# A change to a kernel

A Trainium2 kernel in raw Bass. Each change is traced through the code before it is run; then its result is given, and at the end why.

## The inputs

From the reference program:

~~~python
kernel_name = 'mk_decoder_postln_d1_seqx_r4_c090d8'
~~~

The reference program's inputs, by name, type and shape:

~~~text
x: float32 [4, 512, 512]
ctx_2048: float32 [4, 64, 512]
L0_attn_Wq: float32 [512, 512]
L0_attn_Wk: float32 [512, 512]
L0_attn_Wv: float32 [512, 512]
L0_attn_Wo: float32 [512, 512]
L0_xattn_ln_w: float32 [512]
L0_xattn_ln_b: float32 [512]
L0_xattn_wq: float32 [2048, 512]
L0_xattn_wq_scale: float32 []
L0_xattn_q_in_scale: float32 [512]
L0_xattn_wqx: float32 [2048, 512]
L0_xattn_wqx_scale: float32 []
L0_xattn_qx_in_scale: float32 [512]
L0_xattn_wk: float32 [1024, 512]
L0_xattn_wk_scale: float32 []
L0_xattn_k_in_scale: float32 [512]
L0_xattn_wv: float32 [1024, 512]
L0_xattn_wv_scale: float32 []
L0_xattn_v_in_scale: float32 [512]
L0_xattn_w_kv_x: float32 [2048, 512]
L0_xattn_qln_w: float32 [128]
L0_xattn_qln_b: float32 [128]
L0_xattn_kln_w: float32 [128]
L0_xattn_kln_b: float32 [128]
L0_xattn_qxln_w: float32 [128]
L0_xattn_qxln_b: float32 [128]
L0_xattn_kxln_w: float32 [128]
L0_xattn_kxln_b: float32 [128]
L0_xattn_wproj: float32 [512, 4096]
L0_xattn_proj_w_scale: float32 []
L0_xattn_proj_in_scale: float32 []
L0_xattn_proj_smooth: float32 [4096]
L0_ffn_w_gate_up: float32 [4096, 512]
L0_ffn_w_down: float32 [512, 2048]
~~~

## The kernel

This version passes the check below. Parts that the changes do not touch are left out, as marked.

~~~python
from contextlib import ExitStack
import concourse.bass as bass
from concourse import mybir
F32 = mybir.dt.float32
F16 = mybir.dt.float16
BF16 = mybir.dt.bfloat16
U16 = mybir.dt.uint16
ALU = mybir.AluOpType
ACT = mybir.ActivationFunctionType
AX = mybir.AxisListType
RADD = bass.bass_isa.ReduceOp.add
RMAX = bass.bass_isa.ReduceOp.max
P = 128
NB = 4
S = 512
D = 512
KT = D // P
ST = S // P
NG = 8
SC = 64
F = 2048
FT = F // P
EPS = 1e-5
# ... lines 24 to 27 left out
Q, QX, K, V = range(4)
WPART = ((Q,), (QX,), (K, V))
WCOL = {Q: 0, QX: 256, K: 512, V: 640}
# ... lines 31 to 33 left out
KVPART = ((0,), (1, 2), (3,), ())
# ... lines 35 to 37 left out
    def do(self, ins):
        ins.then_inc(self.sem, 1)
        self.n += 1
    def sync(self):
        self.eng.wait_ge(self.sem, self.base + self.n)
def build(nc, a, out):
    ctx = ExitStack()
    with ctx:
        def sem(name):
            return ctx.enter_context(nc.semaphore(name))
        def sb(stack, name, shape, dt=F32):
            return stack.enter_context(nc.sbuf_tensor(name, shape, dt))
        bank = [ctx.enter_context(nc.psum_tensor(f"bank{i}", [P, 512], F32)) for i in range(8)]
        S0, S1, T0, T1, OB, P0, P1, MB = bank
        SB_, TB_ = [S0, S1], [T0, T1]
        MBh = MB[:, :].bitcast(BF16)
        x1 = sb(ctx, "x1", [P, NB * ST, D])
# ... lines 55 to 70 left out
        pscale = sb(ctx, "pscale", [P, 1])
        smT = sb(ctx, "smT", [P, NG, 4])
        rsT = sb(ctx, "rsT", [P, NG, 4])
        cst = sb(ctx, "cst", [P, 6, 8])
        CPOW = cst[:, 4, 0:7]
# ... lines 76 to 80 left out
        winv = sb(ctx, "winv", [P, 2])
        bnB = sb(ctx, "bnB", [P, 7, 6])
        mvB = sb(ctx, "mvB", [P, 7, 2])
# ... lines 84 to 89 stand in the diff
        rstd = sb(ctx, "rstd", [P, ST])
        yb0 = sb(ctx, "yb0", [P, D], BF16)
        yb = sb(ctx, "yb", [P, 2, D], BF16)
        ymag = sb(ctx, "ymag", [P, D], BF16)
        yck = sb(ctx, "yck", [P, 2, D], BF16)
        ysum = sb(ctx, "ysum", [P, D], BF16)
# ... lines 96 to 98 left out
        Wq, Wk, Wv, Wo = (sb(stA, f"W{c}", [P, KT, D]) for c in "qkvo")
        xT = sb(stA, "xT", [P, 2, KT, S])
        qm = sb(stA, "qm", [P, ST, D])
        kA = sb(stA, "kA", [P, ST, D])
        vT = sb(stA, "vT", [P, KT, S])
        pA = sb(stA, "pA", [P, KT, D])
        xn = sb(stA, "xn", [P, ST, D])
# ... lines 106 to 110 left out
        stB = ExitStack()
        wst = sb(stB, "wst", [P, 2, KT, 256])
        whq = sb(stB, "whq", [P, 2, KT, 512], F16)
        wlq = sb(stB, "wlq", [P, 2, KT, 512], F16)
        whk = sb(stB, "whk", [P, KT, 256], F16)
        wlk = sb(stB, "wlk", [P, KT, 256], F16)
        wpst = sb(stB, "wpst", [P, 4, D])
# ... lines 118 to 124 stand in the diff
        kxr = sb(stB, "kxr", [P, P])
        VB = sb(stB, "VB", [P, 4, 256])
        kxn = sb(stB, "kxn", [P, P])
        qT = sb(stB, "qT", [P, 4, S])
        kT = sb(stB, "kT", [P, S])
        kxT = sb(stB, "kxT", [P, P])
        pr = sb(stB, "pr", [P, 2, S])
        prT = sb(stB, "prT", [P, 2, ST, 2, P])
        px = sb(stB, "px", [P, ST, 2, SC])
        pxT = sb(stB, "pxT", [P, ST, P])
        nmx = sb(stB, "nmx", [P, ST, 2])
        su = sb(stB, "su", [P, ST, 4])
        ri = sb(stB, "ri", [P, 2])
        xmx = sb(stB, "xmx", [P, ST, 2])
        rix = sb(stB, "rix", [P, ST, 2])
        cq = sb(stB, "cq", [P, 2, D], BF16)
        wa = sb(stB, "wa", [P, (W1 + W2)])
        stB.close()
# ... lines 143 to 149 left out
        xib = sb(stC, "xib", [P, D], BF16)
        xiT = sb(stC, "xiT", [P, 2, KT, P], BF16)
        hs = sb(stC, "hs", [P, 2, D])
# ... lines 153 to 156 left out
        yo = sb(stC, "yo", [P, 2, D])
# ... lines 158 to 165 left out
        names = """small_loaded x_loaded w_loadedq w_loadedk w_loadedv w_loadedo ctx_loaded
            wkx_loaded wpst_loaded
            ident_set insc_ready hlq_ready insc_max smax_ready gain_ready
            dve_own pool_own
            qA_made kA_made sA_made vA_made mA_made yA_made xA_turned
            qA_out kA_out pA_exp vA_out mA_out xA_out
# ... lines 172 to 178 stand in the diff
            xi_added xi_made xit_made xit_out gu_made silu_done h_made hr_added hb_ready ht_made ht_out dn_made y_ready
            varX_ready varY_ready rstdX_ready rstdY_ready yo_ready""".split()
# ... lines 181 to 186 left out
        TT = NB * NG
# ... lines 188 to 191 left out
        def split_weights(g, c, k):
            if c in (K, V):
                lo = WCOL[c] - WCOL[K]
                return whk[:, k, lo:lo + P], wlk[:, k, lo:lo + P]
            lo = WCOL[c]
            return whq[:, g % 2, k, lo:lo + 256], wlq[:, g % 2, k, lo:lo + 256]
        def staged(part, c, k):
            lo = WCOL[c] - WCOL[WPART[part % 3][0]]
            return wst[:, part % 2, k, lo:lo + WIDE[c]]
# ... lines 201 to 203 left out
        def _(sp):
            def load_xT(b, slot):
                sp.dma_start(xT[:, slot], a["xT"][b].rearrange("(k p) n -> p k n", p=P)).then_inc(xt_loaded[slot], 16)
# ... lines 207 to 213 left out
            for b in range(NB):
                sp.dma_start(x1[:, b * ST:(b + 1) * ST], a["x"][b].rearrange("(t p) n -> p t n", p=P)).then_inc(s["x_loaded"], 16)
# ... lines 216 to 221 left out
            def load_proj(part):
                if part >= 2:
                    sp.wait_ge(s["wl_ready"], 2 * (part - 1))
                lo = WCOL[WPART[part % 3][0]]
                sp.dma_start(wst[:, part % 2], ktile(a["wcat"][part // 3])[:, :, lo:lo + 256]).then_inc(wst_loaded[part % 2], 16)
            def load_context(g):
                if g:
                    sp.wait_ge(s["kvx_made"], 2 * g)
                sp.dma_start(wkx[:], a["wkvx"][g].rearrange("(k p) n -> p k n", p=P)).then_inc(s["wkx_loaded"], 16)
# ... lines 231 to 234 left out
            def copy_vx(u):
                even, odd = (2 * u) % 4, (2 * u + 1) % 4
                sp.wait_ge(s["kvx_out"], u + 1)
# ... lines 238 to 268 left out
            sp.wait_ge(s["proj_q_made"], 4 * TT)
            sp.wait_ge(s["proj_kv_made"], 3 * TT)
# ... lines 271 to 292 left out
        def _(pe):
            mm = nc.tensor.matmul
# ... lines 295 to 306 left out
            def stage_a(b, slot, first):
                pe.wait_ge(xt_loaded[slot], 16 * (b // 2) + 16)
                if first:
                    pe.wait_ge(s["w_loadedq"], 16)
                for i in range(ST):
                    if not first:
                        pe.wait_ge(s["yA_added"], ST * b + (i + 1 - ST))
                    product(bank[i][:], lambda k: xT[:, slot, k, i * P:(i + 1) * P], lambda k: Wq[:, k, :]).then_inc(s["qA_made"], 1)
# ... lines 315 to 318 left out
                for i in range(ST):
                    pe.wait_ge(s["qA_out"], ST * b + i + 1)
                    product(bank[i][:], lambda k: xT[:, slot, k, i * P:(i + 1) * P], lambda k: Wk[:, k, :]).then_inc(s["kA_made"], 1)
# ... lines 322 to 328 left out
                for f in range(KT):
                    product(bank[f][:], lambda k: Wv[:, k, f * P:(f + 1) * P], lambda k: xT[:, slot, k, :]).then_inc(s["vA_made"], 1)
# ... lines 331 to 343 left out
            def project(dst, c, n, j):
                b = n % NB
                for k in range(KT):
                    for m, w in enumerate(split_weights(n // NB, c, k)):
                        ins = mm(dst, XQ[:, c, k, b * S + j * P:b * S + (j + 1) * P], w,
# ... lines 349 to 354 stand in the diff
                    ins = project(P0[:, 256 * i:256 * i + 256], c, n, j)
                ins.then_inc(s["proj_q_made"], 1)
            def proj_kv(n, part):
                if 3 * n + part:
                    pe.wait_ge(s["kv_out"], 3 * n + part)
                if n % NB == 0 and part == 0:
# ... lines 361 to 367 stand in the diff
                        ins = project(P1[:, 256 * i + lo:256 * i + lo + P], c, n, j)
                ins.then_inc(s["proj_kv_made"], 1)
            def kvx(u):
                for k in range(KT):
                    ins = mm(P1[:, 0:256], cT[:, k, (u % 2) * P:(u % 2 + 1) * P], wkx[:, k, :], start=(k == 0), stop=(k == KT - 1))
                ins.then_inc(s["kvx_made"], 1)
            def turn_q(n, j):
                pe.wait_ge(s["nq_ready"], 4 * n + j + 1)
                for h in range(4):
# ... lines 377 to 389 stand in the diff
                n, st = T // ST, T % ST
# ... lines 391 to 399 stand in the diff
                for h in range(2):
                    ins = mm(OB[:, (2 + h) * P:(3 + h) * P], VB[:, n % 4, h * P:(h + 1) * P], pxT[:, st, :], start=True, stop=True)
# ... lines 402 to 409 stand in the diff
            pe.wait_ge(s["xq_ready"], KT * (NB - 1))
            pe.wait_ge(s["ctx_loaded"], 16)
# ... lines 412 to 419 stand in the diff
                if j:
                    if j > 1:
                        pe.wait_ge(s["qt_out"], j - 1)
                    turn_q(0, j - 1)
            pe.wait_ge(s["qt_out"], 3)
            turn_k(0)
            turn_kx(0)
            def pair(g, b, first, last):
                n = 4 * g + b
                nxt = not (last and b == 3)
                for st in range(ST):
                    T = 4 * n + st
                    if st == 0:
                        pe.wait_ge(s["kt_out"], n + 1)
                    for h in range(2):
                        if T:
                            pe.wait_ge(s["exp_done"], 2 * T + (h - 1))
# ... lines 437 to 468 stand in the diff
                            pe.wait_ge(s["pxt_out"], n + 1)
                        elif T:
                            pe.wait_ge(s["pt_out"], 2 * T + (h - 1))
# ... lines 472 to 474 left out
                        if h == 0 and st == 0:
                            pe.wait_ge(s["qt_out"], 4 * n + 3)
                            turn_q(n, 3)
                        if h == 0 and st in (1, 2) and nxt:
                            if st == 1:
                                pe.wait_ge(s["xs_sub"], n + 1)
                            else:
                                pe.wait_ge(s["qt_out"], 4 * n + 4 + 1)
# ... lines 483 to 507 stand in the diff
                            for h in range(2):
                                ins = mm(MB[:, (t * 2 + h) * SC:(t * 2 + h + 1) * SC], qT[:, 2 + h, t * P:(t + 1) * P],
                                         kxT[:, (b % 2) * SC:(b % 2 + 1) * SC], start=True, stop=True)
                        ins.then_inc(s["xs_made"], 1)
# ... lines 512 to 520 stand in the diff
            for g in range(1, NG - 1):
                for b in range(NB):
                    pair(g, b, False, False)
            for b in range(NB):
# ... lines 525 to 531 stand in the diff
            def turn_x(t, par):
                pe.wait_ge(s["xi_made"], t + 1)
                if par or not (isinstance(t, int) and t == 0):
# ... lines 535 to 538 left out
            def gate_up(t, par, first):
                pe.wait_ge(s["xit_out"], t + 1)
                for j in range(4):
                    for half in range(2):
# ... lines 543 to 548 left out
                        col = half * F + j * D
                        for k in range(KT):
                            ins = mm(dst[:], xiT[:, par, k, :], wgu[:, k, col:col + D], start=(k == 0), stop=(k == KT - 1))
# ... lines 552 to 571 left out
            pe.wait_ge(s["acc_done"], LT)
# ... lines 573 to 588 left out
        def _(act):
            act_f = nc.scalar.activation
            def copy(dst, src):
                return act_f(dst, src, ACT.Copy)
            def x_out(b):
                for k in range(KT):
# ... lines 595 to 597 left out
                    act_f(xL[:, k, :], bank[4 + k][:], ACT.Identity, bias=lnc[:, 1, k:k + 1], scale=lnc[:, 0, k:k + 1]).then_inc(s["xA_out"], 1)
            act.wait_ge(s["small_loaded"], 16 * 5)
            for b in range(NB):
                for i in range(ST):
                    act.wait_ge(s["qA_made"], ST * b + i + 1)
                    copy(qm[:, i, :], bank[i][:]).then_inc(s["qA_out"], 1)
                if b:
                    x_out(b - 1)
                for i in range(ST):
                    act.wait_ge(s["kA_made"], ST * b + i + 1)
                    copy(kA[:, i, :], bank[i][:]).then_inc(s["kA_out"], 1)
                for e in range(KT):
                    act.wait_ge(s["maxA_ready"], KT * b + e + 1)
                    act_f(pA[:, e, :], bank[4 + e][:], ACT.Exp, bias=mxA[:, e:e + 1], scale=0.25, accum_out=suA[:, e:e + 1]).then_inc(s["pA_exp"], 1)
                for f in range(KT):
                    act.wait_ge(s["vA_made"], KT * b + f + 1)
                    copy(vT[:, f, :], bank[f][:]).then_inc(s["vA_out"], 1)
                for f in range(KT):
                    act.wait_ge(s["mA_made"], KT * b + f + 1)
                    copy(qm[:, f, :], bank[4 + f][:]).then_inc(s["mA_out"], 1)
            x_out(NB - 1)
            def split_high(part, ks):
                act.wait_ge(wst_loaded[part % 2], 16 * (part // 2) + 16)
                for c in WPART[part % 3]:
                    for k in ks:
                        ins = act_f(split_weights(part // 3, c, k)[0], staged(part, c, k), ACT.Copy, scale=srel[:, c, k:k + 1])
                ins.then_inc(s["wh_ready"], 1)
            def rows_proj(g):
                act.wait_ge(s["wpst_loaded"], 16 * g + 16)
# ... lines 627 to 643 stand in the diff
                for half in range(2):
                    lo = half * SC
                    ins = copy(VB[lo:lo + SC, (2 * u + half) % 4, half * P:(half + 1) * P], P1[lo:lo + SC, P:2 * P])
                ins.then_inc(s["kvx_out"], 1)
            def qt_out(n, j):
                act.wait_ge(s["qt_made"], 4 * n + j + 1)
                for c in range(2):
                    ins = act_f(qT[:, 2 * c:2 * c + 2, j * P:(j + 1) * P], MB[:, c * 256:(c + 1) * 256].rearrange("p (h s) -> p h s", h=2),
                                ACT.Identity, scale=hlq[:, 2 * c:2 * c + 1], bias=hlq[:, 2 * c + 1:2 * c + 2])
                ins.then_inc(s["qt_out"], 1)
            def kt_out(n):
                act.wait_ge(s["kt_made"], n + 1)
                act_f(kT[:, :], MB[:, :], ACT.Identity, scale=hln[:, 2:3], bias=hln[:, 3:4]).then_inc(s["kt_out"], 1)
            def kxt_out(u):
                act.wait_ge(s["kxt_made"], u + 1)
                act_f(kxT[:, :], P1[:, 256:256 + P], ACT.Identity, scale=hln[:, 6:7], bias=hln[:, 7:8]).then_inc(s["kxt_out"], 1)
# ... lines 660 to 662 left out
            for part in range(3):
                split_high(part, (0, 1))
                split_high(part, (2, 3))
# ... lines 666 to 672 stand in the diff
            kxt_out(0)
            act.wait_ge(s["gain_ready"], 1)
            rows_proj(0)
            def sum_abs(g, b, n, first):
# ... lines 677 to 679 left out
                act_f(wa[:, 0:W1], wa[:, 0:W1], ACT.Abs, accum_out=asum[:, b, 0:1])
                act_f(wa[:, W1:W1 + W2], wa[:, W1:W1 + W2], ACT.Abs, accum_out=asum[:, b, 1:2]).then_inc(s["abs_made"], 1)
            def ob_out(T):
# ... lines 683 to 685 left out
                for c in range(4):
                    ins = act_f(yb[:, T % 2, c * P:(c + 1) * P], OB[:, c * P:(c + 1) * P], ACT.Copy, scale=rsT[:, T // 16, c:c + 1])
                ins.then_inc(s["ob_out"], 1)
            def pair(g, b, first, last):
                n = 4 * g + b
# ... lines 691 to 712 stand in the diff
                            act.wait_ge(s["av_made"], T - 1)
                        copy(prT[:, st % 2, :, h, :], TB_[h][:].rearrange("p (t s) -> p t s", t=ST)).then_inc(s["pt_out"], 1)
                        if h == 0 and st == 0:
                            qt_out(n, 3)
                        if h == 0 and st in (1, 2) and nxt:
                            qt_out(n + 1, st - 1)
                        if h == 1 and st == 3 and nxt:
                            qt_out(n + 1, 2)
                    if st == 2:
                        if nxt and b % 2:
                            kxt_out((n + 1) // 2)
# ... lines 724 to 729 left out
                    if st == 0:
                        if nxt and b % 2:
                            kvx_out((n + 1) // 2)
# ... lines 733 to 739 stand in the diff
                for b in range(NB):
                    pair(g, b, False, False)
            for b in range(NB):
                pair(NG - 1, b, False, True)
            LT = 4 * TT
            ob_out(LT - 1)
            NT = NB * ST
            def xt_out(t, par):
                act.wait_ge(s["xit_made"], t + 1)
                copy(xiT[:, par, :, :], MBh[:, 0:512].rearrange("p (c s) -> p c s", c=4)).then_inc(s["xit_out"], 1)
            def xi_out(t, par):
                act.wait_ge(s["xi_added"], t + 1)
                if par or not (isinstance(t, int) and t == 0):
                    act.wait_ge(s["xit_made"], t)
                act_f(xib[:], xi[:], ACT.Copy, bias=-INT_ROUND).then_inc(s["xi_made"], 1)
            def silu(t, par, j, first=False):
# ... lines 756 to 758 left out
                act_f(hs[:, j % 2, :], bank[(2 * j) % 4][:], ACT.Silu, scale=am2[:, par, 0:1]).then_inc(s["silu_done"], 1)
            def hb_out(t, j, first):
# ... lines 761 to 763 left out
                act_f(hb[:, j * D:(j + 1) * D], hi_[:, j * D:(j + 1) * D], ACT.Copy, bias=-INT_ROUND).then_inc(s["hb_ready"], 1)
            def h_out(t, first):
                for u in range(2):
# ... lines 767 to 769 left out
                    copy(hT[:, 8 * u:8 * u + 8, :], bank[4 + u][:, :].bitcast(BF16).rearrange("p (c s) -> p c s", c=8)).then_inc(s["ht_out"], 1)
            for c in range(12):
                act.wait_ge(s["tern_scaled"], c + 1)
                act_f(tern(c), wch[:, c % NCH, :], ACT.Copy, bias=-INT_ROUND).then_inc(s["tern_int"], 1)
# ... lines 774 to 799 left out
        def _(dve):
# ... lines 801 to 840 left out
            v.tensor_scalar(geps[:], gain[:], EPS, None, ALU.mult).then_inc(s["hlq_ready"], 1)
            v.tensor_scalar(rsT[:, :, 0:2], rsT[:, :, 0:2], vgain[:, 0:1], None, ALU.mult).then_inc(s["gain_ready"], 1)
# ... lines 843 to 864 left out
            for b in range(NB):
# ... lines 866 to 868 left out
                for e in range(KT):
# ... lines 870 to 872 left out
                    v.tensor_scalar(mxA[:, e:e + 1], riA[:, e:e + 1], -0.25, None, ALU.mult).then_inc(s["maxA_ready"], 1)
                for e in range(KT):
# ... lines 875 to 877 left out
                    v.tensor_scalar(pA[:, e, :], pA[:, e, :], riA[:, e:e + 1], None, ALU.mult).then_inc(s["pA_scaled"], 1)
# ... lines 879 to 881 left out
                for i in range(ST):
                    dve.wait_ge(s["yA_made"], ST * b + i + 1)
                    v.tensor_tensor(x1[:, b * ST + i, :], bank[i][:], x1[:, b * ST + i, :], ALU.add).then_inc(s["yA_added"], 1)
                dve.wait_ge(s["yA_added"], ST * b + ST)
                ln_rows(lambda t: x1[:, b * ST + t, :], lambda t: x1[:, b * ST + t, :], None, False, 2 * b + 1)
                own.sync()
                ln_rows(lambda t: x1[:, b * ST + t, :], lambda t: xn[:, t, :], s["xn_ready"], True, 2 * b + 2)
            def split_low(part, half):
                dve.wait_ge(s["wh_ready"], 2 * part + half + 1)
                for c in WPART[part % 3]:
                    for k in (2 * half, 2 * half + 1):
                        wh, wl = split_weights(part // 3, c, k)
                        ins = v.scalar_tensor_tensor(out=wl, in0=staged(part, c, k), scalar=srel[:, c, k:k + 1],
# ... lines 895 to 903 stand in the diff
                        dve.wait_ge(s["kv_out"], 3 * n + j + 1)
                    v.bn_stats(bnB[:, 4 + i, :], KV[:, par, t, 0:P])
                    slots.append(4 + i)
                if j == 0 and n % 2 == 0:
                    dve.wait_ge(s["kvx_out"], n // 2 + 1)
                    v.bn_stats(bnB[:, 6, :], kxr[:, :])
                    slots.append(6)
                own.do(v.memset(pad[:], 0.0))
                own.sync()
# ... lines 913 to 928 stand in the diff
                    own.do(v.reciprocal(ri[:, h:h + 1], su[:, st, h:h + 1]))
                    own.sync()
                    v.tensor_scalar(pr[:, h, :], pr[:, h, :], ri[:, h:h + 1], None, ALU.mult).then_inc(s["pr_scaled"], 1)
            def round_terms(T):
                par = T % 2
                dve.wait_ge(s["ob_out"], T + 1)
                own.do(v.tensor_scalar(yb[:, par], yb[:, par], FP8_MAX, -FP8_MAX, ALU.min, ALU.max))
                own.sync()
                own.do(v.tensor_scalar(ymag[:].bitcast(U16), yb[:, par].bitcast(U16), 0x7F80, None, ALU.bitwise_and))
                own.sync()
                own.do(v.tensor_scalar(yck[:, par], ymag[:], FP8_TINY, FP8_ROUND, ALU.max, ALU.mult))
                own.sync()
                own.do(v.tensor_tensor(ysum[:], yb[:, par], yck[:, par], ALU.add))
                own.sync()
                if T >= 2:
                    dve.wait_ge(s["out_made"], T - 1)
# ... lines 945 to 951 stand in the diff
            own.do(v.memset(mvB[:], 0.0))
            own.sync()
            for part in range(3):
                split_low(part, 0)
                split_low(part, 1)
            for j in range(4):
# ... lines 958 to 990 stand in the diff
                        xs = MB[:, :].rearrange("p (t h s) -> p t h s", h=2, t=ST)
                        own.do(v.tensor_reduce(xmx[:, :, :], xs, AX.X, ALU.max))
                        own.sync()
# ... lines 994 to 999 stand in the diff
                        own.do(v.reciprocal(rix[:], su[:, :, 2:4]))
                        own.sync()
# ... lines 1002 to 1009 stand in the diff
                for b in range(NB):
                    pair(g, b, False, False)
            for b in range(NB):
                pair(NG - 1, b, False, True)
            LT = 4 * TT
# ... lines 1015 to 1022 stand in the diff
            own.sync()
            own.do(v.reciprocal(winv[:], wsc[:]))
            own.sync()
            accumulate(LT - 1, 15)
            dve.wait_ge(s["acc_done"], LT)
            NT = NB * ST
            def stats(src, slot, done):
                own.do(v.bn_stats(bnC[:, slot, :], src))
                own.sync()
                v.memset(padC[:], 0.0)
                v.bn_aggr(mvC[:, slot, :], bnC[:, slot, :]).then_inc(done, 1)
            def scales(par, w, wait=None):
                own.do(v.tensor_scalar(am[:, w, 1:2], am[:, w, 0:1], EPS, 1.0 / 127.0, ALU.max, ALU.mult))
                own.sync()
                own.do(v.reciprocal(am2[:, par, 2 + w:3 + w], am[:, w, 1:2]))
                own.do(v.tensor_scalar(am2[:, par, w:w + 1], am[:, w, 1:2], wsc[:, w:w + 1], None, ALU.mult))
                own.sync()
            def x_stats(t):
                stats(x1[:, t, :], 0, s["varX_ready"])
            def x_prepare(t, par):
# ... lines 1043 to 1051 left out
                v.tensor_scalar(xi[:], x1[:, t, :], am2[:, par, 2:3], INT_ROUND, ALU.mult, ALU.add).then_inc(s["xi_added"], 1)
            def h_make(t, par, j):
                dve.wait_ge(s["gu_made"], 8 * t + 2 * j + 2)
                dve.wait_ge(s["silu_done"], 4 * t + j + 1)
                v.scalar_tensor_tensor(out=hh[:, par, j * D:(j + 1) * D], in0=bank[(2 * j + 1) % 4][:], scalar=am2[:, par, 0:1],
                                       in1=hs[:, j % 2, :], op0=ALU.mult, op1=ALU.mult).then_inc(s["h_made"], 1)
# ... lines 1058 to 1062 left out
            def h_round(t, par, j, first):
                if not first:
                    dve.wait_ge(s["hb_ready"], 4 * t + (j - 3))
                v.tensor_scalar(hi_[:, j * D:(j + 1) * D], hh[:, par, j * D:(j + 1) * D], am2[:, par, 3:4], INT_ROUND,
                                ALU.mult, ALU.add).then_inc(s["hr_added"], 1)
            def y_make(t, par):
                dve.wait_ge(s["dn_made"], t + 1)
                v.scalar_tensor_tensor(out=y[:], in0=bank[6][:], scalar=am2[:, par, 1:2], in1=x1[:, t, :],
                                       op0=ALU.mult, op1=ALU.add).then_inc(s["y_ready"], 1)
                dve.wait_ge(s["y_ready"], t + 1)
                stats(y[:], 1, s["varY_ready"])
            def y_out(t, par, stores):
# ... lines 1075 to 1077 left out
                v.tensor_scalar(yo[:, par], y[:], mvC[:, 1, 0:1], rsC[:, 1:2], ALU.subtract, ALU.mult).then_inc(s["yo_ready"], 1)
            def tern_scale(c):
                w = 0 if c < 8 else 1
                dve.wait_ge(chunk_loaded[c % NCH], 16 * (c // NCH + 1))
                v.tensor_scalar(wch[:, c % NCH, :], wch[:, c % NCH, :], winv[:, w:w + 1], INT_ROUND, ALU.mult, ALU.add).then_inc(s["tern_scaled"], 1)
# ... lines 1083 to 1100 left out
            def two_tiles(turn, first, last):
                for par in range(2):
# ... lines 1103 to 1116 left out
                    if not f:
                        stores = turn + (par - 1)
                        y_out(t - 1, 1 - par, None if isinstance(turn, int) and stores == 0 else stores)
                    if not last and not (isinstance(t, int) and t + 3 >= NT):
# ... lines 1121 to 1131 left out
        def _(pool):
            g = nc.gpsimd
            own = Chain(pool, s["pool_own"])
            for m in (identf, identb):
                own.do(g.memset(m[:], 0.0))
            own.sync()
# ... lines 1138 to 1144 stand in the diff
            pool.wait_ge(s["insc_max"], 1)
            g.partition_all_reduce(smax[:], smaxp[:], P, RMAX).then_inc(s["smax_ready"], 1)
            for i in range(2 * NB):
                pool.wait_ge(s["varA_ready"], i + 1)
                own.do(g.tensor_tensor(vE[:], mv[:, :, 1], cst[:, 2, 0:ST], ALU.add))
                own.sync()
                g.tensor_tensor(rstd[:], vE[:], cst[:, 4, 0:ST], ALU.pow).then_inc(s["rstdA_ready"], 1)
# ... lines 1152 to 1159 stand in the diff
                for st in range(ST):
                    T = 4 * n + st
                    if nxt:
# ... lines 1163 to 1179 left out
            def deviation(slot, var, count, done):
# ... lines 1181 to 1183 left out
                g.tensor_tensor(rsC[:, slot:slot + 1], vC[:, slot:slot + 1], cst[:, 4, 0:1], ALU.pow).then_inc(done, 1)
# ... lines 1185 to 1236 left out
~~~

## The check

Each version is built for the chip and then run in the instruction-level simulator with its race detector on. The run must end, and the outputs must be finite and agree with the reference within bounds. A version can fail by a data race, a semaphore race, a deadlock, NaN or inf, wrong values, a read of memory that it has not written, or a refusal by the build. The simulator fills memory that was never written with NaN and refuses most reads of bytes that still belong to an earlier tile. The race detector takes semaphore waits and drains, with what follows from them, as order. Queue order serves between TensorE's matmuls and transposes, except in the row-tile case below; on another engine it does not order a compute instruction's write after an earlier compute instruction's read, whatever the distance. It also counts as data races, when nothing orders them, two engines on one PSUM bank and 32-partition quadrant, reads included; two matmuls from different row tiles of one tiling mode into one bank and quadrant; and two Pool instructions in which different Q7 cores both read or both write the same 16 partitions, the cores being counted from each operand's start partition. A wait on an engine's compute instruction covers its earlier compute instructions. Most reads of SBUF or PSUM bytes last written under another tensor's name are refused, padding included.

## Change 1, to the kernel above

~~~diff
--- before.py
+++ after.py
@@ -84,6 +84,8 @@
         pad = sb(ctx, "pad", [P, 1])
         gvar = sb(ctx, "gvar", [P, 7])
         rdev = sb(ctx, "rdev", [P, 7])
+        nbias = sb(ctx, "nbias", [P, 4])
+        nmean = sb(ctx, "nmean", [P, 4])
         mv = sb(ctx, "mv", [P, ST, 2])
         bnA = sb(ctx, "bnA", [P, ST, 6])
         vE = sb(ctx, "vE", [P, ST])
@@ -118,7 +120,6 @@
         wp = sb(stB, "wp", [P, 4, D], BF16)
         wkx = sb(stB, "wkx", [P, KT, 256])
         cT = sb(stB, "cT", [P, KT, NB * SC])
-        raw = sb(stB, "raw", [P, D])
         nq = sb(stB, "nq", [P, 2, D])
         KV = sb(stB, "KV", [P, 2, ST, 256])
         kn = sb(stB, "kn", [P, ST, P])
@@ -172,7 +173,7 @@
             maxA_ready pA_scaled yA_added varA_ready rstdA_ready xn_ready xq_ready
             scores_made proj_q_made proj_kv_made kvx_made av_made pt_made qt_made kt_made kxt_made
             xs_made pxt_made out_made
-            max_ready exp_done raw_out kv_out kvx_out qt_out kt_out kxt_out ob_out pt_out pxt_out xexp_done
+            max_ready exp_done kn_ready kv_out kvx_out qt_out kt_out kxt_out ob_out pt_out pxt_out xexp_done
             bn_ready stats_ready nq_ready pr_scaled xs_sub px_scaled cq_ready acc_done
             wh_ready wl_ready wp_ready vx_cleared vx_copied
             abs_loaded abs_made abs_added abs_ready absum_ready tern_scaled tern_int tern_made
@@ -349,6 +350,8 @@
                                  start=(k == 0 and m == 0), stop=(k == KT - 1 and m == 1))
                 return ins
             def proj_q(n, j):
+                if 4 * n + j:
+                    pe.wait_ge(s["nq_ready"], 4 * n + j)
                 for i, c in enumerate((Q, QX)):
                     if n % NB == 0 and j == 0:
                         pe.wait_ge(s["wl_ready"], 6 * (n // NB) + 2 * (i + 1))
@@ -361,7 +364,7 @@
                     pe.wait_ge(s["wl_ready"], 6 * (n // NB) + 6)
                 if part == 0:
                     pe.wait_ge(s["kvx_out"], n // 2 + 1)
-                    if n >= 2:
+                    if n:
                         pe.wait_ge(s["kxt_out"], (n - 1) // 2 + 1)
                 for i, j in enumerate(KVPART[part]):
                     for c, lo in ((K, 0), (V, P)):
@@ -377,13 +380,13 @@
                     ins = nc.tensor.transpose(MB[:, h * P:(h + 1) * P], nq[:, j % 2, h * P:(h + 1) * P], identf[:])
                 ins.then_inc(s["qt_made"], 1)
             def turn_k(n):
-                pe.wait_ge(s["nq_ready"], 4 * n + 3)
+                pe.wait_ge(s["kn_ready"], 3 * n + 3)
                 for t in range(ST):
                     ins = nc.tensor.transpose(MB[:, t * P:(t + 1) * P], kn[:, t, :], identf[:])
                 ins.then_inc(s["kt_made"], 1)
             def turn_kx(n):
                 pe.wait_ge(s["ident_set"], 2)
-                pe.wait_ge(s["nq_ready"], 4 * n + 1)
+                pe.wait_ge(s["kn_ready"], 3 * n + 1)
                 pe.wait_ge(s["kv_out"], 3 * n + 3)
                 nc.tensor.transpose(P1[:, 256:256 + P], kxn[:, :], identf[:]).then_inc(s["kxt_made"], 1)
             def av(T):
@@ -391,9 +394,13 @@
                 pe.wait_ge(s["pt_out"], 2 * T + 2)
                 if T:
                     pe.wait_ge(s["ob_out"], T)
+                if T >= 2:
+                    pe.wait_ge(s["acc_done"], T - 1)
                 for t in range(ST):
                     mm(OB[:, 0:2 * P], KV[:, n % 2, t, P:2 * P], prT[:, st % 2, t, :, :].rearrange("p h s -> p (h s)"),
                        start=(t == 0), stop=(t == ST - 1))
+            def av_context(T):
+                n, st = T // ST, T % ST
                 if st == 0:
                     pe.wait_ge(s["pxt_out"], n + 1)
                     pe.wait_ge(s["vx_copied"], 32 * (n // 2) + 32)
@@ -402,8 +409,9 @@
                 ins.then_inc(s["av_made"], 1)
             def project_out(T):
                 pe.wait_ge(s["cq_ready"], T + 1)
+                pe.wait_ge(s["ob_out"], min(T + 2, 4 * TT))
                 for c in range(4):
-                    ins = mm(P0[:, :], cq[:, T % 2, c * P:(c + 1) * P], wp[:, c, :], start=(c == 0), stop=(c == 3))
+                    ins = mm(OB[:, :], cq[:, T % 2, c * P:(c + 1) * P], wp[:, c, :], start=(c == 0), stop=(c == 3))
                 ins.then_inc(s["out_made"], 1)
             pe.wait_ge(s["xA_out"], KT * NB)
             pe.wait_ge(s["yA_added"], ST * NB)
@@ -412,8 +420,6 @@
             pe.wait_ge(s["wkx_loaded"], 16)
             kvx(0)
             for j in range(4):
-                if j:
-                    pe.wait_ge(s["raw_out"], j)
                 if j < 3:
                     proj_kv(0, j)
                 proj_q(0, j)
@@ -437,32 +443,32 @@
                         if h == 0:
                             pe.wait_ge(s["qt_out"], 4 * n + st + 1)
                         mm(SB_[h][:], qT[:, h, st * P:(st + 1) * P], kT[:, :], start=True, stop=True).then_inc(s["scores_made"], 1)
+                    if nxt and st in (1, 2):
+                        proj_kv(n + 1, st)
                     if st == 1:
                         pe.wait_ge(s["px_scaled"], n + 1)
                         pe.wait_ge(s["pt_out"], 2 * T - 1)
                         for t in range(ST):
                             ins = nc.tensor.transpose(T0[:, t * P:(t + 1) * P], px[:, t, :, :].rearrange("p h c -> p (h c)"), identf[:])
                         ins.then_inc(s["pxt_made"], 1)
-                    def next_proj():
-                        if T >= 3:
-                            pe.wait_ge(s["acc_done"], T - 2)
-                        if st < 3:
-                            proj_kv(n + 1, st)
-                        pe.wait_ge(s["raw_out"], 4 * n + 4 + st)
-                        proj_q(n + 1, st)
-                    if nxt and st in (1, 3):
-                        next_proj()
                     if T:
                         av(T - 1)
-                    if nxt and st == 2:
-                        next_proj()
+                    if nxt and st == 1:
+                        proj_q(n + 1, st)
+                    if T:
+                        av_context(T - 1)
+                    if nxt and st > 1:
+                        proj_q(n + 1, st)
+                    if nxt and st == 0 and b % 2 == 0:
+                        proj_kv(n + 1, 0)
+                    if nxt and st == 0 and b % 2:
+                        pe.wait_ge(s["kv_out"], 3 * n + 3)
+                        if b == 3:
+                            pe.wait_ge(s["wkx_loaded"], 16 * g + 32)
+                        kvx((n + 1) // 2)
                     if nxt and st == 3:
                         pe.wait_ge(s["qt_out"], 4 * n + 4 + 2)
                         turn_k(n + 1)
-                    if st == 0 and T >= 2:
-                        pe.wait_ge(s["acc_done"], T - 2)
-                        pe.wait_ge(s["raw_out"], 4 * n + 4)
-                        project_out(T - 2)
                     for h in range(2):
                         pe.wait_ge(s["pr_scaled"], 2 * T + h + 1)
                         if st == 1 and h == 0:
@@ -483,25 +489,14 @@
                             turn_q(n + 1, st - 1)
                     if st == 2 and nxt and b % 2:
                         turn_kx(n + 1)
-                    if st and T >= 2:
+                    if T >= 2:
                         if b == 0 and st == 2:
                             pe.wait_ge(s["wp_ready"], g + 1)
-                        if T >= 3:
-                            pe.wait_ge(s["acc_done"], T - 2)
-                        pe.wait_ge(s["raw_out"], 4 * n + 4 + (st + 1 if nxt else 0))
                         project_out(T - 2)
                     if st == 3 and nxt:
                         pe.wait_ge(s["kt_out"], n + 2)
                         turn_q(n + 1, 2)
                     if st == 0:
-                        if nxt:
-                            if b % 2:
-                                pe.wait_ge(s["kv_out"], 3 * n + 3)
-                                if b == 3:
-                                    pe.wait_ge(s["wkx_loaded"], 16 * g + 32)
-                                kvx((n + 1) // 2)
-                            else:
-                                proj_kv(n + 1, 0)
                         pe.wait_ge(s["qt_out"], 4 * n + 4)
                         pe.wait_ge(s["kxt_out"], n // 2 + 1)
                         for t in range(ST):
@@ -512,9 +507,6 @@
                         if nxt:
                             if b % 2:
                                 proj_kv(n + 1, 0)
-                            if T >= 2:
-                                pe.wait_ge(s["acc_done"], T - 1)
-                            pe.wait_ge(s["raw_out"], 4 * n + 4)
                             proj_q(n + 1, 0)
             for b in range(NB):
                 pair(0, b, True, False)
@@ -525,7 +517,7 @@
                 pair(NG - 1, b, False, True)
             LT = 4 * TT
             av(LT - 1)
-            pe.wait_ge(s["acc_done"], LT - 2)
+            av_context(LT - 1)
             project_out(LT - 2)
             pe.wait_ge(s["acc_done"], LT - 1)
             project_out(LT - 1)
@@ -627,17 +619,16 @@
                 for c in range(4):
                     ins = copy(wp[:, c, :], wpst[:, c, :])
                 ins.then_inc(s["wp_ready"], 1)
-            def raw_kv(n, j, par):
-                act.wait_ge(s["proj_q_made"], 4 * n + j + 1)
-                if not (isinstance(n, int) and 4 * n + j == 0):
-                    act.wait_ge(s["nq_ready"], 4 * n + j)
-                copy(raw[:, :], P0[:, :]).then_inc(s["raw_out"], 1)
-                kv_copy(n, j, par)
-            def kv_copy(n, part, par):
-                if KVPART[part]:
-                    act.wait_ge(s["proj_kv_made"], 3 * n + part + 1)
-                    lo, hi = KVPART[part][0], KVPART[part][-1] + 1
-                    copy(KV[:, par, lo:hi, :].rearrange("p t c -> p (t c)"), P1[:, 0:256 * (hi - lo)]).then_inc(s["kv_out"], 1)
+            def q_norm(n, j):
+                act.wait_ge(s["stats_ready"], 4 * n + j + 1)
+                for h in range(4):
+                    ins = act_f(nq[:, j % 2, h * P:(h + 1) * P], P0[:, h * P:(h + 1) * P], ACT.Identity,
+                                scale=rdev[:, h:h + 1], bias=nbias[:, h:h + 1])
+                ins.then_inc(s["nq_ready"], 1)
+            def kv_copy(n, part):
+                act.wait_ge(s["proj_kv_made"], 3 * n + part + 1)
+                lo, hi = KVPART[part][0], KVPART[part][-1] + 1
+                copy(KV[:, n % 2, lo:hi, :].rearrange("p t c -> p (t c)"), P1[:, 0:256 * (hi - lo)]).then_inc(s["kv_out"], 1)
             def kvx_out(u):
                 act.wait_ge(s["kvx_made"], u + 1)
                 copy(kxr[:, :], P1[:, 0:P])
@@ -666,7 +657,9 @@
             act.wait_ge(s["vx_cleared"], 1)
             kvx_out(0)
             for j in range(4):
-                raw_kv(0, j, 0)
+                if j < 3:
+                    kv_copy(0, j)
+                    q_norm(0, j)
                 if j:
                     qt_out(0, j - 1)
             kt_out(0)
@@ -691,22 +684,24 @@
                 nxt = not (last and b == 3)
                 for st in range(ST):
                     T = 4 * n + st
+                    if st == 0:
+                        q_norm(n, 3)
+                    elif nxt:
+                        q_norm(n + 1, st - 1)
                     for h in range(2):
                         act.wait_ge(s["max_ready"], 2 * T + h + 1)
                         if T:
                             act.wait_ge(s["pt_made"], 2 * T + (h - 1))
                         act_f(pr[:, h, :], SB_[h][:], ACT.Exp, bias=nmx[:, st, h:h + 1], accum_out=su[:, st, h:h + 1]).then_inc(s["exp_done"], 1)
-                    if st == 1:
-                        act.wait_ge(s["pxt_made"], n + 1)
-                        copy(pxT[:, :, :].rearrange("p t s -> p (t s)"), T0[:, :]).then_inc(s["pxt_out"], 1)
-                    if nxt and st in (1, 3):
-                        raw_kv(n + 1, st, (b + 1) % 2)
+                        if st == 1 and h == 0:
+                            act.wait_ge(s["pxt_made"], n + 1)
+                            copy(pxT[:, :, :].rearrange("p t s -> p (t s)"), T0[:, :]).then_inc(s["pxt_out"], 1)
+                    if nxt and st in (1, 2):
+                        kv_copy(n + 1, st)
                     if T:
                         ob_out(T - 1)
                     if nxt and st == 3:
                         kt_out(n + 1)
-                    if nxt and st == 2:
-                        raw_kv(n + 1, st, (b + 1) % 2)
                     for h in range(2):
                         act.wait_ge(s["pt_made"], 2 * T + h + 1)
                         if h == 0 and T >= 2:
@@ -733,7 +728,7 @@
                         act.wait_ge(s["xs_sub"], n + 1)
                         act_f(px[:, :, :, :], px[:, :, :, :], ACT.Exp).then_inc(s["xexp_done"], 1)
                         if nxt:
-                            raw_kv(n + 1, 0, (b + 1) % 2)
+                            kv_copy(n + 1, 0)
             for b in range(NB):
                 pair(0, b, True, False)
             for g in range(1, NG - 1):
@@ -895,9 +890,9 @@
                                                      in1=wh, op0=ALU.mult, op1=ALU.subtract)
                 ins.then_inc(s["wl_ready"], 1)
             def head_stats(n, j, par):
-                dve.wait_ge(s["raw_out"], 4 * n + j + 1)
+                dve.wait_ge(s["proj_q_made"], 4 * n + j + 1)
                 for h in range(4):
-                    v.bn_stats(bnB[:, h, :], raw[:, h * P:(h + 1) * P])
+                    v.bn_stats(bnB[:, h, :], P0[:, h * P:(h + 1) * P])
                 slots = list(range(4))
                 for i, t in enumerate(KVPART[j]):
                     if i == 0:
@@ -913,16 +908,13 @@
                 for h in slots:
                     ins = v.bn_aggr(mvB[:, h, :], bnB[:, h, :])
                 ins.then_inc(s["bn_ready"], 1)
-            def head_norm(n, j, par):
+            def k_norm(n, j, par):
                 dve.wait_ge(s["stats_ready"], 4 * n + j + 1)
                 if j == 0 and n % 2 == 0:
                     v.tensor_scalar(kxn[:, :], kxr[:, :], mvB[:, 6, 0:1], rdev[:, 6:7], ALU.subtract, ALU.mult)
                 for i, t in enumerate(KVPART[j]):
-                    v.tensor_scalar(kn[:, t, :], KV[:, par, t, 0:P], mvB[:, 4 + i, 0:1], rdev[:, 4 + i:5 + i], ALU.subtract, ALU.mult)
-                for h in range(4):
-                    ins = v.tensor_scalar(nq[:, j % 2, h * P:(h + 1) * P], raw[:, h * P:(h + 1) * P], mvB[:, h, 0:1], rdev[:, h:h + 1],
-                                          ALU.subtract, ALU.mult)
-                ins.then_inc(s["nq_ready"], 1)
+                    ins = v.tensor_scalar(kn[:, t, :], KV[:, par, t, 0:P], mvB[:, 4 + i, 0:1], rdev[:, 4 + i:5 + i], ALU.subtract, ALU.mult)
+                ins.then_inc(s["kn_ready"], 1)
             def scale_rows(T, st):
                 for h in range(2):
                     dve.wait_ge(s["exp_done"], 2 * T + h + 1)
@@ -945,7 +937,7 @@
                 v.tensor_tensor(cq[:, par, :], ysum[:], yck[:, par], ALU.subtract).then_inc(s["cq_ready"], 1)
             def accumulate(T, slot):
                 dve.wait_ge(s["out_made"], T + 1)
-                v.scalar_tensor_tensor(out=x1[:, slot, :], in0=P0[:, :], scalar=pscale[:, 0:1], in1=x1[:, slot, :],
+                v.scalar_tensor_tensor(out=x1[:, slot, :], in0=OB[:, :], scalar=pscale[:, 0:1], in1=x1[:, slot, :],
                                        op0=ALU.mult, op1=ALU.add).then_inc(s["acc_done"], 1)
             dve.wait_ge(s["yA_made"], ST * NB)
             dve.wait_ge(s["wh_ready"], 1)
@@ -958,33 +950,27 @@
                 quant_x(NB - 1, j)
                 head_stats(0, j, 0)
                 if j < 3:
-                    head_norm(0, j, 0)
+                    k_norm(0, j, 0)
             def pair(g, b, first, last):
                 n = 4 * g + b
                 nxt = not (last and b == 3)
                 for st in range(ST):
                     T = 4 * n + st
-                    if T >= 3 and st != 1:
+                    if T >= 3:
                         accumulate(T - 3, (4 * b + st - 3) % 16)
                     for h in range(2):
                         dve.wait_ge(s["scores_made"], 2 * T + h + 1)
                         v.tensor_reduce(nmx[:, st, h:h + 1], SB_[h][:], AX.X, ALU.max, negate=True).then_inc(s["max_ready"], 1)
-                    if st == 0:
-                        head_norm(n, 3, b % 2)
-                    elif nxt:
-                        head_norm(n + 1, st - 1, (b + 1) % 2)
+                    if T >= 2:
+                        round_terms(T - 2)
+                    if nxt and st:
+                        k_norm(n + 1, st - 1, (b + 1) % 2)
                     scale_rows(T, st)
-                    if nxt and st in (1, 3):
-                        head_stats(n + 1, st, (b + 1) % 2)
-                    if T:
-                        round_terms(T - 1)
-                    if nxt and st == 2:
+                    if nxt and st:
                         head_stats(n + 1, st, (b + 1) % 2)
                     if b < 3 and not last and st == 3:
                         split_low(3 * (g + 1) + b, 0)
                     if st == 0:
-                        if T >= 2:
-                            accumulate(T - 2, (4 * b - 2) % 16)
                         if b and not last:
                             split_low(3 * (g + 1) + b - 1, 1)
                         dve.wait_ge(s["xs_made"], n + 1)
@@ -994,6 +980,8 @@
                         v.tensor_tensor(px[:].rearrange("p t h s -> p (t h) s"), MB[:, :].rearrange("p (u s) -> p u s", s=SC),
                                         xmx[:].rearrange("p t h -> p (t h)").unsqueeze(2).to_broadcast([P, 2 * ST, SC]),
                                         ALU.subtract).then_inc(s["xs_sub"], 1)
+                        if nxt:
+                            head_stats(n + 1, 0, (b + 1) % 2)
                         dve.wait_ge(s["xexp_done"], n + 1)
                         own.do(v.tensor_reduce(su[:, :, 2:4], px[:, :, :, :], AX.X, ALU.add))
                         own.sync()
@@ -1002,8 +990,6 @@
                         v.tensor_tensor(px[:].rearrange("p t h s -> p (t h) s"), px[:].rearrange("p t h s -> p (t h) s"),
                                         rix[:].rearrange("p t h -> p (t h)").unsqueeze(2).to_broadcast([P, 2 * ST, SC]),
                                         ALU.mult).then_inc(s["px_scaled"], 1)
-                        if nxt:
-                            head_stats(n + 1, 0, (b + 1) % 2)
             for b in range(NB):
                 pair(0, b, True, False)
             for g in range(1, NG - 1):
@@ -1015,8 +1001,9 @@
             dve.wait_ge(s["abs_added"], NG)
             v.tensor_reduce(asum2[:], asum1[:].rearrange("p b w -> p w b"), AX.X, ALU.add).then_inc(s["abs_ready"], 1)
             accumulate(LT - 3, 13)
+            round_terms(LT - 2)
+            accumulate(LT - 2, 14)
             round_terms(LT - 1)
-            accumulate(LT - 2, 14)
             dve.wait_ge(s["absum_ready"], 1)
             own.do(v.tensor_scalar(wsc[:, 0:1], asum3[:, 0:1], 1.0 / (2 * F * D), EPS, ALU.mult, ALU.max))
             own.do(v.tensor_scalar(wsc[:, 1:2], asum3[:, 1:2], 1.0 / (F * D), EPS, ALU.mult, ALU.max))
@@ -1138,7 +1125,7 @@
             for m in (identf, identb):
                 g.affine_select(out=m[:], in_=m[:], compare_op=ALU.not_equal, fill=1.0, base=0, pattern=[[-1, P]],
                                 channel_multiplier=1).then_inc(s["ident_set"], 1)
-            for i, c in enumerate((32.0, 1.0 / P, EPS, 0.5, -0.5)):
+            for i, c in enumerate((32.0, 1.0 / P, EPS, 0.5, -0.5, -1.0)):
                 own.do(g.memset(cst[:, i, :], c))
             own.do(g.memset(asum1[:], 0.0))
             own.sync()
@@ -1152,8 +1139,13 @@
             def deviations(tile):
                 pool.wait_ge(s["bn_ready"], tile + 1)
                 own.do(g.tensor_tensor(gvar[:], mvB[:, :, 1], geps[:], ALU.add))
-                own.sync()
-                g.tensor_tensor(rdev[:], gvar[:], CPOW, ALU.pow).then_inc(s["stats_ready"], 1)
+                own.do(g.tensor_tensor(nmean[:], mvB[:, 0:4, 0], cst[:, 5, 0:4], ALU.mult))
+                own.sync()
+                if tile:
+                    pool.wait_ge(s["nq_ready"], tile)
+                own.do(g.tensor_tensor(rdev[:], gvar[:], CPOW, ALU.pow))
+                own.sync()
+                g.tensor_tensor(nbias[:], nmean[:], rdev[:, 0:4], ALU.mult).then_inc(s["stats_ready"], 1)
             def pair(gr, b, first, last):
                 n = 4 * gr + b
                 nxt = not (last and b == 3)
~~~

### Trace

1. Hunks in order.
- SBUF gains `nbias` and `nmean` [P,4]; `raw` (2048 bytes per partition) goes. Semaphore `raw_out` goes and `kn_ready` arrives.
- PE: `proj_q` waits `nq_ready`. `proj_kv` waits `kxt_out` from n=1. `turn_k` and `turn_kx` use `kn_ready`. `av` is split, with an `acc_done` wait. `project_out` writes OB, and the slot order changes.
- ACT: `q_norm` reads P0 and writes `nq`; `kv_copy` stands alone; `pxt_out` sits between the exps.
- DVE: `head_stats` reads P0; `k_norm` keeps only the k side; `accumulate` reads OB; `round_terms(T-2)`.
- Pool: `cst` row 5 is -1.0, and `deviations` adds `nmean` and `nbias`.

2. Operands. `cst` is `[P, 6, 8]`, so row 5 exists, and it is memset before `own.sync()`. `bn_stats` on P0 is a VectorE fp32 PSUM read with a single tensor input. `q_norm` is an Identity activation with [P,1] scale and bias in SBUF and a PSUM source. Pool touches only `mvB`, `cst`, `rdev`, `nmean` and `nbias`, all SBUF. `P0*rdev + (-mean*rdev)` equals the old `(raw-mean)*rdev` up to rounding.

3. P0 (bank 5): can two engines meet there? `proj_q(n,j)` increments `proj_q_made` to 4n+j+1. DVE waits for that, runs `bn_stats`, then `bn_ready`. Pool gives `stats_ready`, and ACT waits 4n+j+1 before reading P0. The next `proj_q` waits `nq_ready` 4n+j (the count before itself): tile 1 waits 1, tile 127 waits 127. No `project_out` uses P0 any more, so each handover has a wait.

4. OB (bank 4): av, ob_out, project_out and accumulate all share it.
- Slot T runs `av(T-1)`, `av_context(T-1)`, later `project_out(T-2)`.
- `project_out(T-2)` waits `ob_out` T, so ACT's read of av(T-1) is over.
- `accumulate(T-2)` waits `out_made` T-1, and `av(T)` waits `acc_done` T-1, which is exactly that accumulate.
- T=2: av(1) needs no accumulate; project_out(0) follows it. T=3: av(2) waits `acc_done` 1, from `accumulate(0)` at the head of DVE slot 3.
- Tail, LT=128: av(127) waits 126, from `accumulate(LT-3)`. project_out(126) waits min(128,128). project_out(127) is behind `acc_done` 127, and min(129,128) keeps the count reachable.

The groups in OB do not interleave: the two-head group of `av` stops before the context matmuls start, and the `proj_q` placed between them is in another bank. A `start` clearing the bank's bits therefore hurts no open sum.

5. `cq`, `yb`. `round_terms(T-2)` in slot T waits `ob_out` T-1, given in ACT slot T-1. It writes `cq` after `out_made` T-3, i.e. project_out(T-4). `project_out(T-2)` waits `cq_ready` T-1. Lines 683 to 685 of `ob_out`, where the wait for overwriting `yb` would be, are left out; with two buffers, a wait on the round_terms two tiles back still resolves one slot earlier.

6. `nq` reuse: may ACT overwrite what PE is turning? q_norm(n,3) in slot 0 writes half 1, last read by turn_q(n,1), and ACT ran `qt_out(n,1)` in the previous slot 2. q_norm(n+1,0) in slot 1 follows qt_out(n,2) from slot 3. q_norm(n+1,1) in slot 2 follows qt_out(n,3). q_norm(n+1,2) in slot 3 follows qt_out(n+1,0). In the prologue, q_norm(0,2) follows qt_out(0,0). `qt_out` waits `qt_made` each time.

7. Pool. `gvar` and `nmean` are both chained before the sync, and `rdev` is synced before `nbias`. The `nbias` instruction increments only `stats_ready`, so is its read of `nmean` ordered before the next tile's write? Tile+1 starts at `bn_ready`, which needs `proj_q_made`, which needs `nq_ready` of the tile, which needs its `stats_ready`. That orders it. `rdev` and `nbias` being overwritten under ACT is closed by `pool.wait_ge(s["nq_ready"], tile)`. DVE's `rdev` reads are in `k_norm(n+1, st-1)`, ahead of `head_stats(n+1, st)` on DVE, so `bn_ready` covers them. The same chain protects `mvB` and `bnB`, and `own.sync()` after the `pad` memset stands between k_norm's reads and `bn_aggr`.

8. P1. proj_kv(1,0) in pair 0 writes the bank that held kxt. The new `if n:` waits `kxt_out` 1, and proj_kv(3,0) waits 2, after turn_kx(2) in pair 1. `kvx((n+1)//2)` waits `kv_out` 3n+3: 6 in pair 1, 12 in pair 3. proj_kv after it waits `kvx_out`. turn_kx(2) waits `kv_out` 9. `kn_ready` rises three times per n (KVPART 0 to 2 are nonempty), so 3n+1 and 3n+3 match. `kn` being overwritten in pair n slot 1 follows DVE's `scores_made` wait, which PE issues after turn_k(n).

9. `KV[:, (n+1)%2]` written in pair n slot 0 was last read by av(4n-1). ACT has waited for `pt_made` of that slot, whose transposes PE issues after av(4n-1). A wait on an engine's compute instruction covers its earlier compute instructions.

10. Cycles, slot 0: PE needs `pr_scaled` (DVE after exp), then qt_out(n,3) from q_norm(n,3), whose stats came a slot before. project_out has its cq and ob_out from earlier in the slot. Then xs. DVE gives `xs_sub`, then `head_stats(n+1,0)` waits proj_q and kv_copy. ACT reaches kv_copy after `xs_sub` and the px exp, neither needing the stats. PE's proj_q needs `nq_ready` 4n+4, already given.
Slot 1: pxt_out falls after exp h=0. PE makes px transposes after both scores, needing only px_scaled and an old pt_out. av_context(4n) gets `pxt_out` n+1.
Slot 3: proj_q(n+1,3) needs q_norm(n+1,2) at the slot's head. turn_k needs `k_norm(n+1,2)`, which precedes scale_rows. ACT's kt_out stands after ob_out, matching PE. No cycle.

11. Prologue: proj_q(0,1) waits 1, with q_norm(0,0) issued before ACT's qt_out(0,0). Pool tile 3 waits `nq_ready` 3. q_norm(0,3) comes in slot 0, where `proj_q(1,0)` waits 4.

12. Weights. project_out(16g) in slot st=2 waits `wp_ready` g+1, and project_out(16g-1) stays in slot 1. The call of `rows_proj` for later groups is in left-out lines. The matching slots did not move.

13. Layout. Without `raw`, `nq` and later stB tensors move 2048 bytes lower against the stA tensors. `nq` now starts at 48 KiB over `qm` and KV at 52 KiB over `qm`/`kA`. Their first writes follow PE's waits on `xA_out` 16 and `yA_added` 16. VB now reaches into `kA`; its clearing is in left-out lines, as is the load of `wa`. The early chunk loads after `proj_q_made` 4*TT could not have covered `raw`, which was still to be written then, so that offset was outside their range.

14. Weighing: no fault appears in the printed lines. The riskiest new access is `project_out` writing OB between two av products; `pe.wait_ge(s["ob_out"], min(T + 2, 4 * TT))` and the `acc_done` T-1 wait in `av` close it. The residual risk is in unseen lines (VB clearing, `wa` load, `yb` wait). The forecast is a pass.

Verdict before the run: it passes the check (chance of passing: 82 in 100).

### Result

The version passed the check. It also gave the right result on a Trainium2 chip.

## Why change 1 passed

A near version failed with a data race:

~~~text
PsumBankConflict: PSUM bank conflict (core 0): PE WRITE(bank6) and the earlier Activation READ(bank6) both use PSUM bank 6, partitions 0-31, and nothing orders them: the earlier instruction is Activation instruction #138 and engine PE is only synchronized with Activation instructions through #137.
Prior Instruction I-12733 : ACT Activation wait:S[kxt_made]>=1 out=[dt.float32@kxT_set:[[128, 128], [1, 128]]] in=[dt.float32@bank6_set+256:[[512, 128], [1, 128]], dt.float32@hln_set+7:[[8, 128], [1, 1]], dt.float32@hln_set+6:[[8, 128], [1, 1]], 0] func=ActivationFunctionType.Identity  update:S[kxt_out]++1
[cut]
~~~

From that version to this one (the hunks that bear on the fault; 11 others are left out):

~~~diff
--- before.py
+++ after.py
@@ -365,5 +365,5 @@
                 if part == 0:
                     pe.wait_ge(s["kvx_out"], n // 2 + 1)
-                    if n >= 2:
+                    if n:
                         pe.wait_ge(s["kxt_out"], (n - 1) // 2 + 1)
                 for i, j in enumerate(KVPART[part]):
~~~

The easiest place to break is P1, bank 6. In pair 0 slot 0, `proj_kv(1, 0)` now runs before the `pr_scaled` waits, close behind the prologue's `kxt_out(0)`, in which ACT reads `P1[:, 256:256 + P]`. The line that orders them is `if n:` over `pe.wait_ge(s["kxt_out"], (n - 1) // 2 + 1)`, which asks for 1 at n=1.

The near version had `if n >= 2:`, so n=1 waited for nothing there. Its message names a PE write and an ACT read of bank6, with the ACT read waiting `kxt_made` >= 1: that is `kxt_out(0)`, instruction #138. PE was synchronized through #137, likely `kt_out(0)`, which PE awaits as `kt_out` 1 before the scores. The PE instruction is cut off; it is likely the first matmul of `proj_kv(1, 0)`.

The kernel before the change also had `if n >= 2:`. There `proj_kv(n + 1, 0)` came after the `pr_scaled` waits. DVE gives `pr_scaled` after `exp_done`, and ACT's first exp stands behind `kxt_out(0)`, so the order followed.

The deciding rule is the stated check, which the message applies: two engines on one bank and quadrant need an order. The PSUM page says the hardware also raises a collision there when the accesses coincide. The final version gave the right result on the chip.

The trace in hindsight. Step 8 decided it, with "The new `if n:` waits `kxt_out` 1"; steps 3 and 4 closed P0 and OB, and their counts recompute.

Step 2 is false in "Pool touches only `mvB`, `cst`, `rdev`, `nmean` and `nbias`": `deviations` also uses `gvar` and `geps`.

Step 10 is false in "needing only px_scaled and an old pt_out": in slot 1 `proj_kv(n + 1, 1)` stands before those transposes and waits `kv_out` 3n+4. `kv_copy(n + 1, 0)` gives that at the end of slot 0, so no cycle follows.

Steps 5, 12 and 13 leaned on left-out lines, and step 13 inferred the range of the early chunk loads. The pass shows that the `yb` reuse, the VB clearing and the `wa` load are acceptable to the check.

To carry over. When a matmul group that writes a shared PSUM bank moves ahead of waits in the first loop trip, check the guard at the smallest index against the prologue's last reader of that bank, since the moved-past waits may have been the only order.
